# A change to a kernel

A Trainium2 kernel in Tile for eight cores. Each change is traced through the code before it is run; then its result is given, and at the end why.

## The inputs

From the reference program:

~~~python
kernel_name = 'mk_decoder_postln_d1_seqx_r4_336016'
~~~

The reference program's inputs, by name, type and shape, before any split over the cores:

~~~text
x: bfloat16 [16, 256, 512]
ctx_512: bfloat16 [16, 256, 128]
L0_attn_Wq: bfloat16 [3, 512, 512]
L0_attn_Wk: bfloat16 [3, 512, 512]
L0_attn_Wv: bfloat16 [3, 512, 512]
L0_attn_fc_w: bfloat16 [512, 512]
L0_attn_fc_b: bfloat16 [512]
L0_xattn_Wq: bfloat16 [512, 512]
L0_xattn_Wkv_expand: bfloat16 [1024, 128]
L0_xattn_Wout: bfloat16 [512, 512]
L0_ffn_gate_w: bfloat16 [64, 512]
L0_ffn_w_gate: bfloat16 [64, 512, 352]
L0_ffn_w_up: bfloat16 [64, 512, 352]
L0_ffn_w_down: bfloat16 [64, 352, 512]
L0_ffn_sh_gate: bfloat16 [704, 512]
L0_ffn_sh_up: bfloat16 [704, 512]
L0_ffn_sh_down: bfloat16 [512, 704]
~~~

## The kernel

This version passes the check below.

~~~python
import numpy as np
import concourse.bass as bass
import concourse.tile as tile
from concourse import mybir
from concourse.kernels.custom_comms import mesh
BF = mybir.dt.bfloat16
F16 = mybir.dt.float16
F32 = mybir.dt.float32
U32 = mybir.dt.uint32
ALU = mybir.AluOpType
ACT = mybir.ActivationFunctionType
AX = mybir.AxisListType
RG = [list(range(8))]
CORES = ("core_a", "core_b", "hbm")
H, F, FSH, NE, CAP = 512, 352, 704, 64, 128
def input_shard_spec():
    return {
        "L0_ffn_w_gate": (CORES, None, None),
        "L0_ffn_w_up": (CORES, None, None),
        "L0_ffn_w_down": (CORES, None, None),
    }
def kernel(tc, ins, outs):
    with tc.sbuf_pool(name="sb", bufs=1) as sb, tc.psum_pool(name="pp", bufs=1) as pp:
        Kern(tc, ins, outs[0], sb, pp).run()
def drain(gen):
    for _ in gen:
        pass
class Kern:
    def __init__(self, tc, ins, out, sb, pp):
        self.tc, self.nc, self.ins, self.out, self.sb, self.pp = tc, tc.nc, ins, out, sb, pp
        nc = tc.nc
        self.V, self.S, self.G, self.T = nc.vector, nc.scalar, nc.gpsimd, nc.tensor
        self.ev = 0
        self.debt = 0.0
        self.ew = {}
        self.filler = iter(())
    def t(self, name, shape, dt, bufs=1, tag=None):
        kw = {} if tag is None else {"tag": tag}
        return self.sb.tile(shape, dt, name=name, bufs=bufs, **kw)
    def k2(self, name, shape, dt):
        return self.t(name, shape, dt, 9, "K2")
    def w4(self, name, shape, dt=BF):
        return self.t(name, shape, dt, 9, "W4")
    def big(self, name, shape, dt=BF):
        return self.t(name, shape, dt, 3, "BIG")
    def bank(self):
        return self.pp.tile([128, 512], F32, name="mm", bufs=4)
    def bank2(self):
        return self.pp.tile([128, 2, 512], F32, name="s", bufs=2)
    def main(self, gen):
        while True:
            with self.tc.high_priority():
                y = next(gen, None)
            if y is None:
                break
            self.debt += y[1]
            while self.debt > 0:
                c = next(self.filler, None)
                if c is None:
                    self.debt = 0.0
                    break
                self.debt -= c[0]
    def copy(self, out_, in_):
        self.ev += 1
        if self.ev % 5 in (1, 3):
            self.V.tensor_copy(out=out_, in_=in_)
        else:
            self.S.copy(out=out_, in_=in_)
    def transpose_to(self, dst, blocks):
        dt = blocks[0].dtype
        tp = self.pp.tile([128, 1024], dt, name="tp", bufs=4, tag="mm")
        o = 0
        for s in blocks:
            n, m = s.shape[0], s.shape[1]
            self.T.transpose(tp[0:m, o:o + n], s, (self.ident16 if dt == F16 else self.ident)[0:n, 0:n])
            o += n
        src = tp[0:m, 0:o]
        if len(dst.shape) == 3:
            src = src.rearrange("p (a b) -> p a b", a=dst.shape[1])
        self.copy(dst, src)
    def weight_T(self, dst, nat, nrt=4, nct=4):
        for ct in range(0, nct, 2):
            blocks = [nat[:, rt, c * 128:(c + 1) * 128] for c in (ct, ct + 1) for rt in range(nrt)]
            self.transpose_to(dst[:, ct:ct + 2, :], blocks)
            yield 0.55, 0
    def layernorm(self, src, dst):
        V, G = self.V, self.G
        st = self.t("st", [128, 6], F32, 2)
        V.bn_stats(out=st[:], in_=src)
        mv = self.t("mv", [128, 2], F32, 2)
        V.bn_aggr(out=mv[:], in_=st[:])
        r = self.t("rs", [128, 1], F32, 2)
        G.tensor_scalar(out=r[:], in0=mv[:, 1:2], scalar1=1e-5, scalar2=None, op0=ALU.add)
        G.tensor_tensor(out=r[:], in0=r[:], in1=self.mhalf[:], op=ALU.pow)
        V.tensor_scalar(out=dst, in0=src, scalar1=mv[:, 0:1], scalar2=r[:], op0=ALU.subtract, op1=ALU.mult)
    def run(self):
        nc, tc = self.nc, self.tc
        self.pid = nc.partition_id()
        self.x2all = [nc.dram_tensor(f"x2_all{b}", [2048, H], F16) for b in range(2)]
        self.ytab = [nc.dram_tensor(f"y_tab{b}", [2048 + 128, H], BF) for b in range(2)]
        self.x1, self.x1T, self.x2h, self.x2T, self.wms, self.y = {}, {}, {}, {}, {}, {}
        self.first_loads()
        self.consts()
        drain(self.products())
        for h in range(3):
            drain(self.scores(0, h))
        drain(self.prep())
        self.filler = self.second_half()
        self.zero_table(0)
        self.main(self.attn_out(0))
        self.main(self.xattn(0))
        self.main(self.route(0))
        while not self.ew:
            next(self.filler)
        self.main(self.experts(0))
        drain(self.filler)
        drain(self.final(0, True))
        with tc.If(self.more > 0):
            self.zero_table(1)
            drain(self.route(1))
            drain(self.experts(1))
            drain(self.final(1, True))
    def second_half(self):
        for h in range(3):
            yield from self.scores(1, h)
        yield from self.attn_out(1)
        yield from self.shared_prep()
        self.ew = {e: self.load_expert(e) for e in range(8)}
        yield from self.shared(0)
        yield from self.xattn(1)
        yield from self.shared(1)
        yield from self.final(1, False)
    def zero_table(self, b):
        self.nc.sync.dma_start(out=self.ytab[b][:, :].rearrange("(a p) e -> p a e", p=128), in_=self.zero[:].unsqueeze(1).broadcast_to([128, 17, 512]))
    def consts(self):
        sb, V, G = self.sb, self.V, self.G
        def mk(name, shape, dt, fill):
            x = self.t(name, shape, dt)
            G.memset(x[:], fill)
            return x
        def asel(x, pattern, op, fill, base, cm):
            G.affine_select(out=x[:], in_=x[:], pattern=pattern, compare_op=op, fill=fill, base=base, channel_multiplier=cm)
        self.ident = mk("ident", [128, 128], BF, 1.0)
        asel(self.ident, [[1, 128]], ALU.is_equal, 0.0, 0, -1)
        self.ident16 = self.t("ident16", [128, 128], F16)
        G.tensor_copy(out=self.ident16[:], in_=self.ident[:])
        self.mhalf = mk("mhalf", [128, 1], F32, -0.5)
        self.ones1 = mk("ones1", [1, 128], BF, 1.0)
        self.maskneg = mk("maskneg", [128, 128], F32, 0.0)
        asel(self.maskneg, [[-1, 128]], ALU.is_ge, -1.0e30, 0, 1)
        self.sel = mk("sel", [128, 4, 128], F16, 0.0)
        for i in range(4):
            asel(self.sel, [[1, 4], [0, 128]], ALU.not_equal, 1.0, 32 * i, -1)
        self.triu = mk("triu", [128, 128], BF, 1.0)
        asel(self.triu, [[1, 128]], ALU.is_ge, 0.0, 0, -1)
        self.bsu = mk("bsu", [128, 8, 16], BF, 1.0)
        asel(self.bsu, [[16, 8], [1, 16]], ALU.is_gt, 0.0, 0, -1)
        asel(self.bsu, [[-16, 8], [0, 16]], ALU.is_ge, 0.0, 0, 1)
        self.onesq = mk("onesq", [128, 128], BF, 1.0)
        zero = mk("zero", [128, 512], BF, 0.0)
        def iota(name, n, base, cm, step=1):
            x = self.t(name, [128, n], F32)
            G.iota(x[:], pattern=[[step, n]], base=base, channel_multiplier=cm, allow_small_or_imprecise_dtypes=True)
            return x
        self.iota_c = iota("iota_c", 128, 0, 0)
        self.iota_p = iota("iota_p", 1, 0, 1)
        self.iota_p1 = iota("iota_p1", 1, 1, 1)
        self.dump = iota("dump", 1, 2048, 1)
        memb = mk("memb", [128, 8], F32, 1.0)
        asel(memb, [[-16, 8]], ALU.is_ge, 0.0, 0, 1)
        asel(memb, [[16, 8]], ALU.is_ge, 0.0, 15, -1)
        gb = self.t("gb", [128, 8], F32)
        G.iota(gb[:], pattern=[[-2048, 8]], base=0, channel_multiplier=128, allow_small_or_imprecise_dtypes=True)
        self.gbX = self.t("gbX", [128, 8], BF)
        V.tensor_tensor(out=self.gbX[:], in0=gb[:], in1=memb[:], op=ALU.mult)
        self.par = self.t("par", [128, 2], F32)
        V.tensor_reduce(out=self.par[:], in_=memb[:].rearrange("p (a b) -> p b a", b=2), axis=AX.X, op=ALU.add)
        self.lim = self.t("lim", [128, 2], F32)
        V.tensor_scalar(out=self.lim[:], in0=self.par[:], scalar1=200.0, scalar2=None, op0=ALU.mult)
        self.zero = zero
    def first_loads(self):
        nc, ins, pid = self.nc, self.ins, self.pid
        self.xn = self.t("xn", [128, 2, 2, 512], BF)
        self.Wq, self.Wk = self.big("Wq", [128, 3, 4, 512]), self.big("Wk", [128, 3, 4, 512])
        for h in range(3):
            for w, n, eng in ((self.Wq, "Wq", nc.sync), (self.Wk, "Wk", nc.scalar)):
                eng.dma_start(out=w[:, h, :, :], in_=ins["L0_attn_" + n][h, :, :].rearrange("(k p) e -> p k e", p=128))
            if h == 0:
                for b in range(2):
                    nc.sync.dma_start(out=self.xn[:, b, :, :], in_=ins["x"][bass.ds(pid + 8 * b, 1), :, :].rearrange("o (q p) e -> p (o q) e", p=128))
        self.fcb = self.t("fcb", [1, 512], BF)
        nc.scalar.dma_start(out=self.fcb[:], in_=ins["L0_attn_fc_b"][:].unsqueeze(0))
    def nat(self, src, kt, cols, eng=None):
        w = self.w4("nat", [128, 4, 512])
        ap = w[:].rearrange("p a b -> p (a b)")[:, 0:kt * cols].rearrange("p (a b) -> p a b", a=kt)
        (eng or self.nc.sync).dma_start(out=ap, in_=src.rearrange("(k p) e -> p k e", p=128))
        return ap
    def products(self):
        T, V, S = self.T, self.V, self.S
        self.xT = self.t("xT", [128, 4, 512], BF)
        self.M = []
        for h in range(3):
            mhi, mlo = self.w4("mhi", [128, 4, 512]), self.w4("mlo", [128, 4, 512])
            for e1 in range(0, 4, 2):
                p = self.bank2()
                for j in range(2):
                    for k in range(4):
                        T.matmul(p[:, j, :], self.Wq[:, h, k, (e1 + j) * 128:(e1 + j + 1) * 128], self.Wk[:, h, k, :], start=k == 0, stop=k == 3)
                    S.copy(out=mhi[:, e1 + j, :], in_=p[:, j, :])
                    V.tensor_tensor(out=mlo[:, e1 + j, :], in0=p[:, j, :], in1=mhi[:, e1 + j, :], op=ALU.subtract)
                yield 2.1, 0
            self.M.append((mhi, mlo))
            if h == 0:
                for et in range(0, 4, 2):
                    self.transpose_to(self.xT[:, et:et + 2, :], [self.xn[:, b, q, e * 128:(e + 1) * 128] for e in (et, et + 1) for b in range(2) for q in range(2)])
        self.pT = self.t("pT", [128, 12, 256], F16)
        self.rz = self.t("rz", [128, 12], F32)
    def scores(self, b, h):
        T, V, S, xT = self.T, self.V, self.S, self.xT
        sc = 1.0 / float(np.sqrt(512.0))
        cb = slice(b * 256, (b + 1) * 256)
        yhi, ylo = self.k2("yhi", [128, 4, 256], BF), self.k2("ylo", [128, 4, 256], BF)
        for e2 in range(0, 4, 2):
            p = self.bank()
            for j in range(2):
                c = slice((e2 + j) * 128, (e2 + j + 1) * 128)
                i = 0
                for k in range(4):
                    for m in self.M[h]:
                        T.matmul(p[:, j * 256:(j + 1) * 256], m[:, k, c], xT[:, k, cb], start=i == 0, stop=i == 7)
                        i += 1
            pv = p[:].rearrange("p (a b) -> p a b", a=2)
            S.copy(out=yhi[:, e2:e2 + 2, :], in_=pv)
            V.tensor_tensor(out=ylo[:, e2:e2 + 2, :], in0=pv, in1=yhi[:, e2:e2 + 2, :], op=ALU.subtract)
            yield 2.1, 0
        p = self.bank()
        for mt in range(2):
            i = 0
            for k in range(4):
                for y in (yhi, ylo):
                    T.matmul(p[:, mt * 256:(mt + 1) * 256], xT[:, k, b * 256 + mt * 128:b * 256 + (mt + 1) * 128], y[:, k, :], start=i == 0, stop=i == 7)
                    i += 1
        idx = (b * 3 + h) * 2
        mx = self.t("mx", [128, 2], F32, 2)
        V.tensor_reduce(out=mx[:], in_=p[:].rearrange("p (m n) -> p m n", m=2), axis=AX.X, op=ALU.max)
        ng = self.t("ng", [128, 2], F32, 2)
        V.tensor_scalar(out=ng[:], in0=mx[:], scalar1=-sc, scalar2=None, op0=ALU.mult)
        z = self.t("zz", [128, 2], F32, 2)
        for mt in range(2):
            S.activation(out=self.pT[:, idx + mt, :], in_=p[:, mt * 256:(mt + 1) * 256], func=ACT.Exp, bias=ng[:, mt:mt + 1], scale=sc, accum_out=z[:, mt:mt + 1])
        z3 = self.t("z3", [128, 2], F32, 2)
        V.tensor_scalar(out=z3[:], in0=z[:], scalar1=3.0, scalar2=None, op0=ALU.mult)
        V.reciprocal(out=self.rz[:, idx:idx + 2], in_=z3[:])
        yield 2.1, 0
    def prep(self):
        nc, ins, pid, T, G = self.nc, self.ins, self.pid, self.T, self.G
        wvn = self.big("wvn", [128, 3, 4, 512])
        for h in range(3):
            nc.scalar.dma_start(out=wvn[:, h, :, :], in_=ins["L0_attn_Wv"][h, :, :].rearrange("(k p) e -> p k e", p=128))
        self.wvT = self.big("wvT", [128, 3, 4, 512])
        for h in range(3):
            yield from self.weight_T(self.wvT[:, h, :, :], wvn[:, h, :, :])
        self.fcT = self.t("fcT", [128, 4, 512], BF)
        yield from self.weight_T(self.fcT, self.nat(ins["L0_attn_fc_w"][:, :], 4, 512))
        wkvT = self.k2("wkvT", [128, 1024], BF)
        n = self.nat(ins["L0_xattn_Wkv_expand"][:, :], 8, 128)
        self.transpose_to(wkvT[:], [n[:, k, :] for k in range(8)])
        cT = self.k2("cT", [128, 512], BF)
        cn = self.k2("cn", [128, 2, 2, 128], BF)
        for b in range(2):
            nc.sync.dma_start(out=cn[:, b, :, :], in_=ins["ctx_512"][bass.ds(pid + 8 * b, 1), :, :].rearrange("o (q p) e -> p (o q) e", p=128))
        self.transpose_to(cT[:], [cn[:, b, q, :] for b in range(2) for q in range(2)])
        self.kT = self.t("kT", [128, 4, 512], F16)
        self.va = self.t("va", [128, 4, 16, 33], F16)
        G.memset(self.va[:], 1.0)
        yield 0.8, 0
        for ot in range(4):
            p = self.bank()
            T.matmul(p[:], wkvT[:, ot * 128:(ot + 1) * 128], cT[:], start=True, stop=True)
            self.copy(self.kT[:, ot, :], p[:])
            p = self.bank()
            T.matmul(p[:], cT[:, ot * 128:(ot + 1) * 128], wkvT[:, 512:1024], start=True, stop=True)
            self.copy(self.va[:, ot, :, 0:32], p[:].rearrange("p (h d) -> p h d", h=16))
            yield 0.5, 0
        self.wqxT = self.t("wqxT", [128, 4, 512], BF)
        yield from self.weight_T(self.wqxT, self.nat(ins["L0_xattn_Wq"][:, :], 4, 512))
        self.woT = self.t("woT", [128, 4, 512], BF)
        yield from self.weight_T(self.woT, self.nat(ins["L0_xattn_Wout"][:, :], 4, 512))
        self.gwT = self.t("gwT", [128, 4, 64], BF)
        gwn = self.k2("gwn", [64, 512], BF)
        nc.sync.dma_start(out=gwn[:], in_=ins["L0_ffn_gate_w"][:, :])
        self.transpose_to(self.gwT[:].rearrange("p a b -> p (a b)"), [gwn[:, ct * 128:(ct + 1) * 128] for ct in range(4)])
        yield 0.3, 0
    def shared_prep(self):
        nc, ins = self.nc, self.ins
        self.sgT = self.t("sgT", [128, 4, 704], BF)
        self.suT = self.t("suT", [128, 4, 704], BF)
        self.sdT = self.t("sdT", [128, 6, 512], BF)
        tail = self.k2("shtail", [64, 2, 512], BF)
        for j, (src, dst) in enumerate(((ins["L0_ffn_sh_gate"], self.sgT), (ins["L0_ffn_sh_up"], self.suT))):
            a = self.nat(src[0:512, :], 4, 512)
            b2 = self.nat(src[512:640, :], 1, 512)
            nc.sync.dma_start(out=tail[:, j, :], in_=src[640:704, :])
            for ct in range(4):
                c = slice(ct * 128, (ct + 1) * 128)
                self.transpose_to(dst[:, ct, :], [a[:, k, c] for k in range(4)] + [b2[:, 0, c], tail[:, j, c]])
                yield 0.45, 0
        sd = ins["L0_ffn_sh_down"]
        a = self.nat(sd[:, 0:512], 4, 512)
        b2 = self.nat(sd[:, 512:704], 4, 192)
        for ft in range(0, 4, 2):
            self.transpose_to(self.sdT[:, ft:ft + 2, :], [a[:, k, f * 128:(f + 1) * 128] for f in (ft, ft + 1) for k in range(4)])
            yield 0.55, 0
        self.transpose_to(self.sdT[:, 4, :], [b2[:, k, 0:128] for k in range(4)])
        self.transpose_to(self.sdT[0:64, 5, :], [b2[:, k, 128:192] for k in range(4)])
        yield 0.55, 0
    def load_expert(self, e):
        nc, ins = self.nc, self.ins
        w = self.w4("ew", [128, 2, 4, F])
        wd = self.w4("ewd", [128, 3, 512])
        for j, n in enumerate(("w_gate", "w_up")):
            nc.sync.dma_start(out=w[:, j, :, :], in_=ins["L0_ffn_" + n][e, :, :].rearrange("(k p) f -> p k f", p=128))
        nc.sync.dma_start(out=wd[:, 0:2, :], in_=ins["L0_ffn_w_down"][e, 0:256, :].rearrange("(k p) f -> p k f", p=128))
        nc.sync.dma_start(out=wd[0:96, 2, :], in_=ins["L0_ffn_w_down"][e, 256:352, :])
        return w, wd
    def attn_out(self, b):
        T, V, S, G = self.T, self.V, self.S, self.G
        v2 = self.big("v2", [128, 2, 6, 512])
        vhi, vlo = v2[:, 0, :, :], v2[:, 1, :, :]
        for h in range(3):
            for mt in range(2):
                idx, j = (b * 3 + h) * 2 + mt, h * 2 + mt
                p = self.bank()
                for k in range(4):
                    T.matmul(p[:], self.xT[:, k, b * 256 + mt * 128:b * 256 + (mt + 1) * 128], self.wvT[:, h, k, :], start=k == 0, stop=k == 3)
                S.activation(out=vhi[:, j, :], in_=p[:], func=ACT.Copy, scale=self.rz[:, idx:idx + 1])
                V.scalar_tensor_tensor(out=vlo[:, j, :], in0=p[:], scalar=self.rz[:, idx:idx + 1], in1=vhi[:, j, :], op0=ALU.mult, op1=ALU.subtract)
                yield 1.05, 0
        ahi = self.k2("ahi", [128, 4, 256], BF)
        alo = self.k2("alo", [128, 4, 256], BF)
        for dt in range(0, 4, 2):
            p = self.bank()
            for jj in range(2):
                i = 0
                for j in range(6):
                    for v in (vhi, vlo):
                        T.matmul(p[:, jj * 256:(jj + 1) * 256], v[:, j, (dt + jj) * 128:(dt + jj + 1) * 128], self.pT[:, b * 6 + j, :], start=i == 0, stop=i == 11)
                        i += 1
            pv = p[:].rearrange("p (a b) -> p a b", a=2)
            S.copy(out=ahi[:, dt:dt + 2, :], in_=pv)
            V.tensor_tensor(out=alo[:, dt:dt + 2, :], in0=pv, in1=ahi[:, dt:dt + 2, :], op=ALU.subtract)
            yield 3.1, 0
        x1 = self.x1[b] = self.t("x1", [128, 2, 512], F32, bufs=2)
        x1b = self.k2("x1b", [128, 2, 512], F16)
        x1T = self.x1T[b] = self.k2("x1T", [128, 4, 256], F16)
        for q in range(2):
            p = self.bank()
            T.matmul(p[:], self.ident[:], self.xn[:, b, q, :], start=True, stop=False)
            T.matmul(p[:], self.ones1[:], self.fcb[:], start=False, stop=False)
            i = 0
            for k in range(4):
                for a in (ahi, alo):
                    T.matmul(p[:], a[:, k, q * 128:(q + 1) * 128], self.fcT[:, k, :], start=False, stop=i == 7)
                    i += 1
            self.layernorm(p[:], x1[:, q, :])
            G.tensor_copy(out=x1b[:, q, :], in_=x1[:, q, :])
            yield 2.6, 0.5 + 2.5 * q
        self.transpose_to(x1T[:], [x1b[:, q, et * 128:(et + 1) * 128] for et in range(4) for q in range(2)])
        yield 0.55, 1
    def xattn(self, b):
        T, V, S, G = self.T, self.V, self.S, self.G
        sc2 = 1.0 / float(np.sqrt(32.0))
        kT, va, x1T, x1 = self.kT, self.va, self.x1T[b], self.x1[b]
        kc = b * 256
        qT = self.k2("qT", [128, 4, 256], F16)
        for ot in range(0, 4, 2):
            p = self.bank()
            for o in (ot, ot + 1):
                for k in range(4):
                    T.matmul(p[:, (o - ot) * 256:(o - ot + 1) * 256], self.wqxT[:, k, o * 128:(o + 1) * 128], x1T[:, k, :], start=k == 0, stop=k == 3)
            self.copy(qT[:, ot:ot + 2, :], p[:].rearrange("p (a b) -> p a b", a=2))
            yield 1.05, 0.3
        nmx = self.t("nmx", [128, 2, 4, 32], F16, 2)
        G.memset(nmx[:], 0.0)
        for hg in range(4):
            for ip in range(2):
                s = self.bank2()
                for j in range(2):
                    r = slice(32 * (2 * ip + j), 32 * (2 * ip + j) + 32)
                    T.matmul(s[:, j, 0:128], qT[r, hg, 0:128], kT[r, hg, kc:kc + 128], start=True, stop=True)
                    T.matmul(s[:, j, 128:384], qT[r, hg, 128:256], kT[r, hg, kc:kc + 256], start=True, stop=True)
                for lo in (0, 256):
                    V.tensor_tensor(out=s[:, :, lo:lo + 128], in0=s[:, :, lo:lo + 128], in1=self.maskneg[:].unsqueeze(1).broadcast_to([128, 2, 128]), op=ALU.add)
                mx = self.t("mx2", [128, 2, 2], F32, 2)
                V.tensor_reduce(out=mx[:, 0, :], in_=s[:, :, 0:128], axis=AX.X, op=ALU.max)
                V.tensor_reduce(out=mx[:, 1, :], in_=s[:, :, 128:384], axis=AX.X, op=ALU.max)
                V.tensor_scalar(out=nmx[:, :, 2 * ip:2 * ip + 2, hg], in0=mx[:], scalar1=-1.0, scalar2=None, op0=ALU.mult)
                yield 0.25, 1.5
        nmT = self.t("nmT", [128, 2, 128], F16, 2)
        self.transpose_to(nmT[:].rearrange("p a b -> p (a b)"), [nmx[:, q, :, :].rearrange("p a b -> p (a b)") for q in range(2)])
        nmb = nmT[:].rearrange("p a q -> p (a q)")
        P = self.big("P", [128, 4, 4, 384], F16)
        yield 0.2, 1
        for hg in range(4):
            for ip in range(2):
                s = self.bank2()
                for j in range(2):
                    i = 2 * ip + j
                    r = slice(32 * i, 32 * i + 32)
                    T.matmul(s[:, j, 0:256], kT[r, hg, kc:kc + 128], qT[r, hg, 0:256], start=True, stop=False)
                    T.matmul(s[:, j, 0:256], self.sel[r, hg, :], nmb[r, :], start=False, stop=True)
                    T.matmul(s[:, j, 256:384], kT[r, hg, kc + 128:kc + 256], qT[r, hg, 128:256], start=True, stop=False)
                    T.matmul(s[:, j, 256:384], self.sel[r, hg, :], nmb[r, 128:256], start=False, stop=True)
                S.activation(out=P[:, hg, 2 * ip:2 * ip + 2, :], in_=s[:, :, 0:384], func=ACT.Exp, scale=sc2)
                yield 0.5, 0.8
            for lo in (0, 256):
                G.affine_select(out=P[:, hg, :, lo:lo + 128], in_=P[:, hg, :, lo:lo + 128], pattern=[[0, 4], [1, 128]], compare_op=ALU.is_ge, fill=0.0, base=0, channel_multiplier=-1)
        o_sb = self.k2("o_sb", [128, 2, 512], F16)
        for hh in range(2):
            for q in range(2):
                ob = self.bank()
                o = ob[:, 0:264].rearrange("p (a d) -> p a d", a=8)
                for j in range(8):
                    hd = hh * 8 + j
                    hg, i = hd // 4, hd % 4
                    if q == 0:
                        T.matmul(o[:, j, :], P[:, hg, i, 0:128], va[:, 2 * b, hd, :], start=True, stop=True)
                    else:
                        T.matmul(o[:, j, :], P[:, hg, i, 128:256], va[:, 2 * b, hd, :], start=True, stop=False)
                        T.matmul(o[:, j, :], P[:, hg, i, 256:384], va[:, 2 * b + 1, hd, :], start=False, stop=True)
                rzx = self.t("rzx", [128, 8, 1], F32, 2)
                V.reciprocal(out=rzx[:], in_=o[:, :, 32:33])
                V.tensor_tensor(out=o_sb[:, q, hh * 256:(hh + 1) * 256].rearrange("p (a d) -> p a d", a=8), in0=o[:, :, 0:32], in1=rzx[:].broadcast_to([128, 8, 32]), op=ALU.mult)
                yield 0.5, 0.5
        oT = self.k2("oT", [128, 4, 256], F16)
        self.transpose_to(oT[:], [o_sb[:, q, et * 128:(et + 1) * 128] for et in range(4) for q in range(2)])
        yield 0.55, 1
        x2h = self.x2h[b] = self.k2("x2h", [128, 2, 512], F16)
        x2l = self.k2("x2l", [128, 2, 512], F16)
        for q in range(2):
            p = self.bank()
            for k in range(4):
                T.matmul(p[:], oT[:, k, q * 128:(q + 1) * 128], self.woT[:, k, :], start=k == 0, stop=k == 3)
            V.tensor_tensor(out=x1[:, q, :], in0=p[:], in1=x1[:, q, :], op=ALU.add)
            self.layernorm(x1[:, q, :], x1[:, q, :])
            S.copy(out=x2h[:, q, :], in_=x1[:, q, :])
            V.tensor_tensor(out=x2l[:, q, :], in0=x1[:, q, :], in1=x2h[:, q, :], op=ALU.subtract)
            yield 1.05, 1 + 2 * q
        x2T = self.x2T[b] = self.t("x2T", [128, 4, 256], F16, bufs=2)
        x2lT = self.k2("x2lT", [128, 4, 256], F16)
        self.transpose_to(x2T[:], [x2h[:, q, et * 128:(et + 1) * 128] for et in range(4) for q in range(2)])
        self.transpose_to(x2lT[:], [x2l[:, q, et * 128:(et + 1) * 128] for et in range(4) for q in range(2)])
        yield 1.1, 0.8
        wms = self.wms[b] = self.t("wms", [128, 2, 64], BF, 2)
        for n in range(2):
            p = self.bank()
            i = 0
            for k in range(4):
                for xx in (x2T, x2lT):
                    T.matmul(p[:, 0:64], xx[:, k, n * 128:(n + 1) * 128], self.gwT[:, k, :], start=i == 0, stop=i == 7)
                    i += 1
            lg = self.t("lg", [128, 64], F32, 2)
            V.tensor_copy(out=lg[:], in_=p[:, 0:64])
            m8 = self.t("m8", [128, 8], F32, 2)
            V.max(out=m8[:], in_=lg[:])
            nm = self.t("nm", [128, 1], F32, 2)
            V.tensor_scalar(out=nm[:], in0=m8[:, 0:1], scalar1=-1.0, scalar2=None, op0=ALU.mult)
            ex = self.t("ex", [128, 64], F32, 2)
            zs = self.t("zs", [128, 1], F32, 2)
            S.activation(out=ex[:], in_=lg[:], func=ACT.Exp, bias=nm[:], scale=1.0, accum_out=zs[:])
            rs = self.t("rsx", [128, 1], F32, 2)
            V.reciprocal(out=rs[:], in_=zs[:])
            mk = self.t("mk", [128, 64], F32, 2)
            V.tensor_scalar(out=mk[:], in0=lg[:], scalar1=m8[:, 5:6], scalar2=None, op0=ALU.is_ge)
            w2 = self.t("w2", [128, 64], F32, 2)
            V.scalar_tensor_tensor(out=w2[:], in0=ex[:], scalar=rs[:], in1=mk[:], op0=ALU.mult, op1=ALU.mult)
            V.scalar_tensor_tensor(out=wms[:, n, :], in0=mk[:], scalar=-1.0, in1=w2[:], op0=ALU.add, op1=ALU.add)
            yield 0.4, 1
    def route(self, b):
        T, V, S, G, tc = self.T, self.V, self.S, self.G, self.tc
        wma = self.k2("wma", [128, 8, 128], BF)
        mesh.tile_mesh_allgather_device(tc, wma[:], self.wms[b][:].rearrange("p q e -> p (q e)"), "R p f -> S p R f", replica_groups=RG)
        mesh.tile_mesh_allgather_device(tc, self.x2all[b][:, :], self.x2h[b][:], "R p q e -> S (R q p) e", sizes={"q": 2, "p": 128}, replica_groups=RG)
        yield 0, 12
        wo = self.t("wo", [128, 8, 16], BF)
        V.tensor_copy(out=wo[:].rearrange("p e g -> p g e"), in_=wma[:].rearrange("p r (q e) -> p (r q) e", q=2)[:, :, bass.ds(self.nc.vector.partition_id() * 8, 8)])
        wflat = wo[:].rearrange("p e g -> p (e g)")
        msk = self.t("msk", [128, 128], BF)
        V.tensor_scalar(out=msk[:], in0=wflat, scalar1=0.0, scalar2=None, op0=ALU.is_ge)
        wr = self.t("wr", [128, 128], BF)
        V.tensor_scalar(out=wr[:], in0=wflat, scalar1=0.0, scalar2=None, op0=ALU.max)
        p = self.bank()
        T.matmul(p[:, 0:128], msk[:], self.triu[:], start=True, stop=True)
        T.matmul(p[:, 128:256], wr[:], self.ident[:], start=True, stop=True)
        T.matmul(p[:, 256:384], self.onesq[:], msk[:], start=True, stop=True)
        tot = self.t("tot", [128, 1], BF)
        V.tensor_copy(out=tot[:], in_=p[:, 127:128])
        T.matmul(p[:, 384:385], self.bsu[:].rearrange("p a b -> p (a b)"), tot[:], start=True, stop=True)
        cnt = self.t("cnt", [128, 8], F32, 2)
        V.tensor_reduce(out=cnt[:], in_=p[:, 256:384].rearrange("p (e g) -> p e g", e=8), axis=AX.X, op=ALU.add)
        oex = self.t("oex", [128, 1], F32)
        V.tensor_copy(out=oex[:], in_=p[:, 384:385])
        oin = self.t("oin", [128, 1], F32)
        V.tensor_tensor(out=oin[:], in0=oex[:], in1=tot[:], op=ALU.add)
        rhs = self.t("rhsX", [128, 2, 256], BF)
        for k in range(2):
            ck = self.t("ck", [128, 128], F32, 2)
            V.tensor_scalar(out=rhs[:, k, 0:128], in0=p[:, 0:128], scalar1=oex[:], scalar2=self.lim[:, k:k + 1], op0=ALU.add, op1=ALU.min)
            V.tensor_scalar(out=rhs[:, k, 128:256], in0=p[:, 128:256], scalar1=self.par[:, k:k + 1], scalar2=None, op0=ALU.mult)
        yield 0, 5
        A = self.t("A", [128, 128], F32)
        V.tensor_scalar(out=A[:], in0=self.iota_c[:], scalar1=oex[:], scalar2=None, op0=ALU.is_ge)
        oh = self.t("oh", [128, 128], BF)
        V.scalar_tensor_tensor(out=oh[:], in0=self.iota_c[:], scalar=oin[:], in1=A[:], op0=ALU.is_lt, op1=ALU.mult)
        pb = self.bank()
        T.matmul(pb[:, 0:8], oh[:], self.gbX[:], start=True, stop=True)
        base = self.t("base", [128, 8], F32)
        V.tensor_copy(out=base[:], in_=pb[:, 0:8])
        G4 = [self.bank() for _ in range(4)]
        for j in range(4):
            r = slice(32 * j, 32 * j + 32)
            T.matmul(G4[j][:], oh[r, :], rhs[r, :, :].rearrange("p a b -> p (a b)"), start=True, stop=True)
        yield 0, 3
        tl = self.t("tl", [128, 8], F32)
        wsel = self.t("wsel", [128, 8], F32, 2)
        for j in range(4):
            Gp = G4[j][:].rearrange("p (k t) -> p k t", k=2)
            Gs = self.t("Gs", [128, 2, 128], F32, 2)
            S.copy(out=Gs[:], in_=Gp[:, :, 0:128])
            ind = self.t("ind", [128, 2, 128], F32, 1)
            V.tensor_scalar(out=ind[:], in0=Gs[:], scalar1=self.iota_p[:], scalar2=None, op0=ALU.is_le)
            V.tensor_reduce(out=tl[:, 2 * j:2 * j + 2], in_=ind[:], axis=AX.X, op=ALU.add)
            ww = self.t("ww", [128, 2, 128], F32, 1)
            V.scalar_tensor_tensor(out=ww[:], in0=Gs[:], scalar=self.iota_p1[:], in1=Gp[:, :, 128:256], op0=ALU.is_equal, op1=ALU.mult)
            V.tensor_reduce(out=wsel[:, 2 * j:2 * j + 2], in_=ww[:], axis=AX.X, op=ALU.add)
            yield 0, 2
        idf = self.t("idf", [128, 8], F32)
        V.tensor_tensor(out=idf[:], in0=tl[:], in1=base[:], op=ALU.add)
        vld = self.t("vld", [128, 8], F32)
        V.tensor_scalar(out=vld[:], in0=cnt[:], scalar1=self.iota_p[:], scalar2=None, op0=ALU.is_gt)
        if b == 1:
            room = self.t("room", [128, 8], F32)
            V.tensor_scalar(out=room[:], in0=self.cnt0[:], scalar1=-1.0, scalar2=float(CAP), op0=ALU.mult, op1=ALU.add)
            V.scalar_tensor_tensor(out=vld[:], in0=room[:], scalar=self.iota_p[:], in1=vld[:], op0=ALU.is_gt, op1=ALU.mult)
        else:
            self.cnt0 = cnt
        dm = self.t("dm", [128, 8], F32)
        V.tensor_scalar(out=dm[:], in0=idf[:], scalar1=self.dump[:], scalar2=None, op0=ALU.subtract)
        V.tensor_tensor(out=dm[:], in0=dm[:], in1=vld[:], op=ALU.mult)
        V.tensor_scalar(out=dm[:], in0=dm[:], scalar1=self.dump[:], scalar2=None, op0=ALU.add)
        ids_s = self.t("ids_s", [128, 8], U32, 2)
        ids_g = self.t("ids_g", [128, 8], U32, 2)
        V.tensor_copy(out=ids_s[:], in_=dm[:])
        V.tensor_scalar(out=idf[:], in0=idf[:], scalar1=2047.0, scalar2=None, op0=ALU.min)
        V.tensor_copy(out=ids_g[:], in_=idf[:])
        self.lists = (ids_g, ids_s, wsel)
        if b == 0:
            self.remaining(wma)
        yield 0, 4
    def remaining(self, wma):
        T, V, nc = self.T, self.V, self.nc
        am = self.k2("am", [128, 1024], BF)
        V.tensor_scalar(out=am[:], in0=wma[:].rearrange("p r f -> p (r f)"), scalar1=0.0, scalar2=None, op0=ALU.is_ge)
        c2 = self.t("c2", [128, 2, 64], F32)
        for j in range(2):
            p = self.bank()
            T.matmul(p[:], self.onesq[:], am[:, j * 512:(j + 1) * 512], start=True, stop=True)
            V.tensor_reduce(out=c2[:, j, :], in_=p[:].rearrange("p (t e) -> p e t", e=64), axis=AX.X, op=ALU.add)
        call = self.t("call", [128, 64], F32)
        V.tensor_tensor(out=call[:], in0=c2[:, 0, :], in1=c2[:, 1, :], op=ALU.add)
        mn = self.t("mn", [128, 1], F32)
        V.tensor_reduce(out=mn[:], in_=call[:], axis=AX.X, op=ALU.min)
        fl = self.t("fl", [128, 1], U32)
        V.tensor_scalar(out=fl[:], in0=mn[:], scalar1=float(CAP), scalar2=None, op0=ALU.is_lt)
        self.more = nc.values_load(fl[0:1, 0:1], min_val=0, max_val=1)
    def shared(self, b):
        T, V, S = self.T, self.V, self.S
        x2T, x2f = self.x2T[b], self.x1[b]
        hsh = self.t("hsh", [128, 6, 256], BF)
        for ft in range(6):
            m = 128 if ft < 5 else 64
            p = self.bank()
            for j, w in enumerate((self.sgT, self.suT)):
                for k in range(4):
                    T.matmul(p[0:m, j * 256:(j + 1) * 256], w[:, k, ft * 128:ft * 128 + m], x2T[:, k, :], start=k == 0, stop=k == 3)
            self.silu_mul(hsh[0:m, ft, :], p[0:m, 0:256], p[0:m, 256:512], [m, 256])
            yield 1.05, 0
        for q in range(2):
            p = self.bank()
            for ft in range(6):
                m = 128 if ft < 5 else 64
                T.matmul(p[:], hsh[0:m, ft, q * 128:(q + 1) * 128], self.sdT[0:m, ft, :], start=ft == 0, stop=ft == 5)
            V.tensor_tensor(out=x2f[:, q, :], in0=p[:], in1=x2f[:, q, :], op=ALU.add)
            yield 1.6, 0
    def silu_mul(self, out_, g, u, shape):
        V, S = self.V, self.S
        n = int(np.prod(shape[1:]))
        th = self.t("th", [128, 384], F16, 2)[0:shape[0], 0:n]
        t2 = self.t("t2", [128, 384], F32, 2)[0:shape[0], 0:n]
        if len(shape) == 3:
            th = th.rearrange("p (a b) -> p a b", a=shape[1])
            t2 = t2.rearrange("p (a b) -> p a b", a=shape[1])
        S.activation(out=th, in_=g, func=ACT.Tanh, scale=0.5)
        V.scalar_tensor_tensor(out=t2, in0=th, scalar=1.0, in1=g, op0=ALU.add, op1=ALU.mult)
        V.scalar_tensor_tensor(out=out_, in0=t2, scalar=0.5, in1=u, op0=ALU.mult, op1=ALU.mult)
    def experts(self, b):
        T, V, S, G, tc = self.T, self.V, self.S, self.G, self.tc
        ids_g, ids_s, wsel = self.lists
        xgs = {}
        def gather(e):
            xgs[e] = self.t("xg", [128, 512], F16, 4)
            G.indirect_dma_start(out=xgs[e][:], out_offset=None, in_=self.x2all[b][:, :], in_offset=bass.IndirectOffsetOnAxis(ap=ids_g[:, e:e + 1], axis=0))
        for e in range(4):
            gather(e)
        yield 0, 3
        for e in range(8):
            w, wd = self.ew.pop(e, None) or self.load_expert(e)
            xg = xgs[e]
            xgT = self.t("xgT", [128, 4, 128], F16, 2)
            self.transpose_to(xgT[:].rearrange("p k c -> p (k c)"), [xg[:, k * 128:(k + 1) * 128] for k in range(4)])
            yield 0.3, 0.3
            pg = self.bank()
            pu = self.bank()
            for j, pt in enumerate((pg, pu)):
                for ft in range(3):
                    m = 128 if ft < 2 else 96
                    for k in range(4):
                        T.matmul(pt[0:m, ft * 128:(ft + 1) * 128], w[:, j, k, ft * 128:ft * 128 + m], xgT[:, k, :], start=k == 0, stop=k == 3)
            he = self.t("he", [128, 3, 128], BF, 2)
            for lo, hi, m in ((0, 2, 128), (2, 3, 96)):
                a = lambda t: t[0:m, lo * 128:hi * 128].rearrange("p (f c) -> p f c", c=128)
                self.silu_mul(he[0:m, lo:hi, :], a(pg), a(pu), [m, hi - lo, 128])
            yield 1.6, 1.5
            p = self.bank()
            for ft in range(3):
                m = 128 if ft < 2 else 96
                T.matmul(p[:], he[0:m, ft, :], wd[0:m, ft, :], start=ft == 0, stop=ft == 2)
            dw = self.t("dw", [128, 512], BF, 2)
            S.activation(out=dw[:], in_=p[:], func=ACT.Copy, scale=wsel[:, e:e + 1])
            G.indirect_dma_start(out=self.ytab[b][:, :], out_offset=bass.IndirectOffsetOnAxis(ap=ids_s[:, e:e + 1], axis=0), in_=dw[:], in_offset=None, compute_op=ALU.add)
            if e < 4:
                gather(e + 4)
            yield 0.8, 0.5
        recv = self.y[b] = [self.big("recv", [128, 8, 512]) for q in range(2)]
        for q in range(2):
            mesh.tile_mesh_alltoall_device(tc, recv[q][:], self.ytab[b][0:2048, :].rearrange("(s q p) e -> q s p e", s=8, q=2)[q], "R S p e -> S p R e", replica_groups=RG)
        yield 0, 12
    def final(self, b, routed):
        T, V, tc = self.T, self.V, self.tc
        for q in range(2):
            fo = self.t("fo", [128, 512], BF, 2)
            z = self.x1[b][:, q, :]
            if routed:
                z = self.k2("z", [128, 512], F32)[:]
                p = self.bank()
                for r in range(8):
                    T.matmul(p[:], self.ident[:], self.y[b][q][:, r, :], start=r == 0, stop=r == 7)
                V.tensor_tensor(out=z, in0=p[:], in1=self.x1[b][:, q, :], op=ALU.add)
            self.layernorm(z, fo[:])
            fall = self.big("fall", [128, 8, 512])
            mesh.tile_mesh_allgather_device(tc, fall[:], fo[:], "R p f -> S p R f", replica_groups=RG)
            self.nc.sync.dma_start(out=self.out[8 * b:8 * b + 8, q * 128:(q + 1) * 128, :].rearrange("r p e -> p r e"), in_=fall[:])
            yield 1, 0
~~~

## The check

Each version is built for the chip and then run in the instruction-level simulator with its race detector on. The run must end, and the outputs must be finite and agree with the reference within bounds. A version can fail by a data race, a semaphore race, a deadlock, NaN or inf, wrong values, a read of memory that it has not written, or a refusal by the build. The simulator fills memory that was never written with NaN and refuses most reads of bytes that still belong to an earlier tile. Tile gives a tile its slot at its first write; tiles of one tag take their slots in the order in which the code first writes them, while other ready work may be reordered; a deadlock over slots is found when the kernel is built.

## Change 1, to the kernel above

~~~diff
--- before.py
+++ after.py
@@ -48,12 +48,8 @@
     def bank2(self):
         return self.pp.tile([128, 2, 512], F32, name="s", bufs=2)
     def main(self, gen):
-        while True:
-            with self.tc.high_priority():
-                y = next(gen, None)
-            if y is None:
-                break
-            self.debt += y[1]
+        for _, slack in gen:
+            self.debt += slack
             while self.debt > 0:
                 c = next(self.filler, None)
                 if c is None:
@@ -107,14 +103,16 @@
         drain(self.prep())
         self.filler = self.second_half()
         self.zero_table(0)
-        self.main(self.attn_out(0))
-        self.main(self.xattn(0))
-        self.main(self.route(0))
-        while not self.ew:
-            next(self.filler)
-        self.main(self.experts(0))
-        drain(self.filler)
-        drain(self.final(0, True))
+        ET = mybir.EngineType
+        with tc.manual_schedule(engines={ET.PE, ET.Activation, ET.DVE, ET.Pool}):
+            self.main(self.attn_out(0))
+            self.main(self.xattn(0))
+            self.main(self.route(0))
+            while not self.ew:
+                next(self.filler)
+            self.main(self.experts(0))
+            drain(self.filler)
+            drain(self.final(0, True))
         with tc.If(self.more > 0):
             self.zero_table(1)
             drain(self.route(1))
@@ -507,7 +505,7 @@
             ck = self.t("ck", [128, 128], F32, 2)
             V.tensor_scalar(out=rhs[:, k, 0:128], in0=p[:, 0:128], scalar1=oex[:], scalar2=self.lim[:, k:k + 1], op0=ALU.add, op1=ALU.min)
             V.tensor_scalar(out=rhs[:, k, 128:256], in0=p[:, 128:256], scalar1=self.par[:, k:k + 1], scalar2=None, op0=ALU.mult)
-        yield 0, 5
+        yield 0, 8
         A = self.t("A", [128, 128], F32)
         V.tensor_scalar(out=A[:], in0=self.iota_c[:], scalar1=oex[:], scalar2=None, op0=ALU.is_ge)
         oh = self.t("oh", [128, 128], BF)
@@ -520,7 +518,6 @@
         for j in range(4):
             r = slice(32 * j, 32 * j + 32)
             T.matmul(G4[j][:], oh[r, :], rhs[r, :, :].rearrange("p a b -> p (a b)"), start=True, stop=True)
-        yield 0, 3
         tl = self.t("tl", [128, 8], F32)
         wsel = self.t("wsel", [128, 8], F32, 2)
         for j in range(4):
@@ -533,7 +530,7 @@
             ww = self.t("ww", [128, 2, 128], F32, 1)
             V.scalar_tensor_tensor(out=ww[:], in0=Gs[:], scalar=self.iota_p1[:], in1=Gp[:, :, 128:256], op0=ALU.is_equal, op1=ALU.mult)
             V.tensor_reduce(out=wsel[:, 2 * j:2 * j + 2], in_=ww[:], axis=AX.X, op=ALU.add)
-            yield 0, 2
+        yield 0, 6
         idf = self.t("idf", [128, 8], F32)
         V.tensor_tensor(out=idf[:], in0=tl[:], in1=base[:], op=ALU.add)
         vld = self.t("vld", [128, 8], F32)
~~~

### Trace

1. The diff, hunk by hunk.
   - `main`: the `high_priority()` wrapper goes. The loop becomes `for _, slack in gen`, and the debt arithmetic is the same.
   - `run`: the block from `attn_out(0)` to `final(0, True)` goes under `tc.manual_schedule` for PE, Activation, DVE and Pool. The SP queue is not in the set. Tags touched by order: mm (4), s (2), K2 (9), W4 (9), BIG (3).
   - `route`: `yield 0, 5` becomes `yield 0, 8`.
   - `route`: the `yield 0, 3` after the G4 matmuls goes.
   - `route`: the per-j `yield 0, 2` becomes one `yield 0, 6` after the loop. Banks G4[0..3] and tiles Gs, ind and ww are touched.

2. `for _, slack in gen` needs every main generator to yield pairs. `attn_out`, `xattn`, `route` and `experts` all do (`yield 1.05, 0`, `yield 0, 12`, `yield 0.3, 0.3`). The filler is still read as `c[0]`. The end of a generator ends the loop as the `None` test did.

3. What the fixed order means: on the four engines the code order becomes the queue order. A tile whose first write needs a slot then waits for an older tile's last access. If that access stands later on the same queues, behind the waiting write or work that depends on it, the engines can wait on each other. The test is therefore a count: it is enough that, at each first write, the tiles of that tag still having accesses in that instruction or later in code order, plus the new one, do not exceed bufs.

4. Tag mm, four banks. Does any main yield leave a bank with unread data?
   - `attn_out`: vhi and vlo read p before `yield 1.05, 0`; pv is read twice before `yield 3.1, 0`; `layernorm(p[:], ...)` comes before its yield.
   - `xattn`: qT's p is copied, ob is read by `reciprocal` and `tensor_tensor`, and lg copies p, each before the yield.
   - `experts`: pg and pu are read by `silu_mul` before `yield 1.6, 1.5`, and p by the dw activation before `yield 0.8, 0.5`.
   - Filler pieces (`scores`, `weight_T`-like transposes, `shared`) also finish their banks before yielding.

   No bank is live at those yields.

5. Tag mm in `route`. The first p holds columns 0 to 384. Its readers are tot, cnt, oex and both k trips of rhs, all before `yield 0, 8`. Afterwards pb is one bank and G4 four, so five tiles meet four slots.
   - First writes run pb, G4[0], G4[1], G4[2], G4[3].
   - G4[3] waits for pb, whose only reader is `V.tensor_copy(out=base[:], in_=pb[:, 0:8])`. That copy precedes every G4 reader on DVE, and its input matmul precedes G4 on PE.
   - Could a filler piece now stand between the G4 matmuls and their readers? With `yield 0, 3` in place it could: its PE matmul would need a G4 slot, and its DVE reads would precede the G4 reads on DVE, a cycle in a fixed order. The removed yields are exactly those two places.
   - At j=0, Gs copies on ACT, then ind, tl, ww and wsel run on DVE; j=1 and j=3 do the same. After j=3 all four banks are free, and only then does `yield 0, 6` come.

   The cycle does not form.

6. Inside that loop, ind and ww have one slot, and Gs two. ind at j=1 waits for `tensor_reduce` into tl at j=0, earlier on DVE. Gs at j=2 waits for ww of j=0, also earlier. Closed.

7. Tag s, two slots of two banks. In `xattn` each s is written, masked, reduced or exponentiated before its yield. `xattn(1)` as filler meets only `route` and `experts`, which use no s. Closed.

8. Tag BIG, three slots, in code order.
   - wvT lives until `attn_out(1)`; v2 of b=0 ends with `attn_out(0)`; P of b=0 lives through the o_sb loop.
   - Does v2 of b=1 overlap all of them? Debt reaches -1.8 at the end of `attn_out(0)`, with scores(1,0) done. The eight 1.5 slacks then run five more pieces, so v2 of b=1 comes after P(0) at the earliest. Live: wvT, P(0), v2(1) = 3, which fits.
   - At the end of `experts` two recv tiles are written. The `while not self.ew` loop forces `attn_out(1)` past, so wvT and v2(1) are gone. P(1) may be live, making 3.
   - fall in `final(1, False)` comes after P(1) ends; recv[0], recv[1] and one fall make 3. The second fall at worst waits for the first one's output DMA, on SP and already issued in code.

   Fits, with no spare.

9. Tag K2, nine slots.
   - Early overlap: ahi, alo and x1b with filler yhi and ylo, 5 live.
   - End of `xattn(0)`: oT, x2h, x2l, later x2lT, against `attn_out(1)`'s ahi, alo, x1b and x1T; at most 8.
   - In `route`: wma, am and possibly x2h(0), against `xattn(1)`'s at most four (oT, x2h, x2l and x2lT). At most 7.

   Below nine throughout.

10. Tag W4. M is six tiles until scores(1,2); prep's nat tiles are done in earlier code. `load_expert` for eight experts is 16 tiles on nine slots, so later loads wait for experts 0 onward. These loads go on `nc.sync`, which the manual set leaves out, so other ready SP work can go ahead. No later `nat` uses the tag within the block. Expert 0's w and wd are among the first nine, so experts can start.

11. Named tiles crossing yields: nmx, nmT, x2T, wms and x1 have two slots for two batches. hsh has one, used by `shared(0)` then `shared(1)` in sequence. xg has four, and `gather(e + 4)` comes after xg[e]'s transposes. Closed.

12. Does an in-order engine read something written only by later code? `shared(0)` in the filler needs x2T[0]. Filler before it costs 18.9 + 18.25 + 5.25, about 42, while main slack up to x2T is about 31, so the name exists. `experts(0)` reads ew after the while loop. `remaining` loads fl after its DVE write. The collectives stand in the same order on all cores. Their inner lines are not printed.

13. Weighing: the data flow and operands are unchanged, so values should stay. The single hazard is a slot cycle under fixed order. The riskiest place is the G4 set holding all four mm banks, closed by moving the yields to `yield 0, 6` after the last reduce. BIG at exactly three is next, closed by `while not self.ew`. The forecast is that the version passes, with residual doubt over unseen collective code under the manual order.

Verdict before the run: it passes the check (chance of passing: 82 in 100).

### Result

The version passed the check.

## Why change 1 passed

A near version deadlocked:

~~~text
concourse.bass_interp.DeadlockException: Deadlock detected!
Tile ewd_1729 (needed by I-1732, InstDMACopy from kernel.py::321) is waiting for a slot of tag 'W4' of pool 'sb' (bufs=9); all of that tag's slots are held by ew_1704, ew_1710, ew_1716, ew_1722, ew_1728, ewd_1705, ewd_1711, ewd_1717, ewd_1723.
Tile mm_1898 (needed by I-1899, InstMatmult from kernel.py::378) is waiting for a slot of tag 'mm' (without tag= or offset=, a tile's tag is its name) of pool 'pp' (bufs=4); all of that tag's slots are held by mm_1889, mm_1890, mm_1891, mm_1892.
If the tiles on a line above must be live at the same time, raise bufs= for their tag or give some of them another tag.
[cut]
~~~

From that version to this one:

~~~diff
--- before.py
+++ after.py
@@ -506,5 +506,5 @@
             V.tensor_scalar(out=rhs[:, k, 0:128], in0=p[:, 0:128], scalar1=oex[:], scalar2=self.lim[:, k:k + 1], op0=ALU.add, op1=ALU.min)
             V.tensor_scalar(out=rhs[:, k, 128:256], in0=p[:, 128:256], scalar1=self.par[:, k:k + 1], scalar2=None, op0=ALU.mult)
-        yield 0, 5
+        yield 0, 8
         A = self.t("A", [128, 128], F32)
         V.tensor_scalar(out=A[:], in0=self.iota_c[:], scalar1=oex[:], scalar2=None, op0=ALU.is_ge)
@@ -519,5 +519,4 @@
             r = slice(32 * j, 32 * j + 32)
             T.matmul(G4[j][:], oh[r, :], rhs[r, :, :].rearrange("p a b -> p (a b)"), start=True, stop=True)
-        yield 0, 3
         tl = self.t("tl", [128, 8], F32)
         wsel = self.t("wsel", [128, 8], F32, 2)
@@ -532,5 +531,5 @@
             V.scalar_tensor_tensor(out=ww[:], in0=Gs[:], scalar=self.iota_p1[:], in1=Gp[:, :, 128:256], op0=ALU.is_equal, op1=ALU.mult)
             V.tensor_reduce(out=wsel[:, 2 * j:2 * j + 2], in_=ww[:], axis=AX.X, op=ALU.add)
-            yield 0, 2
+        yield 0, 6
         idf = self.t("idf", [128, 8], F32)
         V.tensor_tensor(out=idf[:], in0=tl[:], in1=base[:], op=ALU.add)
~~~

The riskiest place is `G4 = [self.bank() for _ in range(4)]`: it takes all four slots of tag `mm`. Under `tc.manual_schedule` PE, Activation, DVE and Pool follow code order. Each G4 bank is freed only by its last reader on DVE, the `ww` operation on `Gp[:, :, 128:256]`.

In the near version `yield 0, 3` stands between the G4 matmuls and those readers, and `yield 0, 2` inside the j loop. At each yield `main` may emit filler. A filler matmul then needs an `mm` bank on PE, and filler DVE work depending on it stands ahead of the G4 readers on DVE. At `yield 0, 3`, with all four G4 banks still unread, PE waits for DVE and DVE for PE.

The message fits: `mm_1898`, needed by matmul I-1899, waits while `mm_1889` to `mm_1892` hold every slot. Four consecutive numbers fit only the G4 list, the one place that takes four banks with no instruction between. Line 378 of the file is the `qT` matmul in `xattn`; `xattn(0)` is over by then, so it belongs to `xattn(1)` in the filler. Numbers 1893 to 1896 leave room for exactly the four G4 matmuls and 1897 for the `qT` tile, so this filler entered at `yield 0, 3`. The `W4` line is likely a consequence: expert loads wait for experts that PE never reaches.

Here both yields are gone and `yield 0, 6` follows the whole loop, so every G4 reader precedes the next filler. The slack total is not quite kept: 5+3+4·2 = 16 before and 8+6 = 14 now, with the closing `yield 0, 4` unchanged; two units fewer, which only moves filler.

On a chip. No chip run of this version is shown, and a pass in the simulator leaves that open.

The trace in hindsight. Step 5 decided it: five banks against four slots, the G4 cycle through a filler matmul, and the removed `yield 0, 3` as its opening. The near version's message bears this out.

Step 8 has one false number: from -1.2 after the two `qT` yields, the eight slacks of 1.5 run six pieces, not five, and finish the scores of batch 1. Its conclusion stands, since the next piece, which first writes v2(1), comes only after the first write of P(0). Its count after the while loop holds wherever `xattn(1)` stands: P(1) ends before `final(1, False)`, so P(1) and a fall never add to the two recv tiles at once.

Step 12's sums recount from the printed yields: 42.4 of filler cost against 31.5 of slack. Step 13's doubt over the collectives' unprinted inner lines is settled for the checker only.

To carry over. When engines are put in fixed code order, check at each yield that lets other work in whether any pool tag's slots are all held by tiles whose last readers come after that yield.
